# Earlier first-head start, reordered vector-engine head work, a skewed Gelu/rounding loop, and a per-batch expert gather handshake

A Trainium2 kernel in raw Bass, reviewed for correctness before it was run.

## The reference

~~~python
import numpy as np
import jax
import jax.numpy as jnp
def _softmax(x, axis=-1):
    return jax.nn.softmax(x, axis=axis)
def _gelu(x):
    return jax.nn.gelu(x, approximate=True)
def _silu(x):
    return jax.nn.silu(x)
def _sigmoid(x):
    return jax.nn.sigmoid(x)
def _layernorm(x, axis=-1, eps=1e-05):
    m = jnp.mean(x, axis=axis, keepdims=True)
    v = jnp.var(x, axis=axis, keepdims=True)
    return (x - m) / jnp.sqrt(v + eps)
def _scatter_add(tgt, idx, src, axis=0):
    return tgt.at[idx].add(src)
def _segment_sum(src, seg, n):
    return jax.ops.segment_sum(src, seg, n)
kernel_name = 'mk_seq_postln_d1_jaxref_r8_26aad3'
def setup_inputs(seed: int=0):
    np.random.seed(seed)
    _w = jnp.asarray
    def _L0_attn_setup():
        import jax, jax.numpy as jnp
        import numpy as np
        import math
        NUM_HEADS = 8
        D_HEAD = 128
        DEPTH = 1
        LAMBDA_INIT = 0.8 - 0.6 * math.exp(-0.3 * DEPTH)
        EPS = 1e-05
        key = jax.random.key(seed)
        ks = jax.random.split(key, 10)
        B, N, D = (2, 256, 128)
        s = 0.02
        return {'X': jax.random.normal(ks[0], (B, N, D), jnp.float32), 'Wq': jax.random.normal(ks[1], (2 * D_HEAD * NUM_HEADS, D), jnp.float32) * s, 'Wk': jax.random.normal(ks[2], (2 * D_HEAD * NUM_HEADS, D), jnp.float32) * s, 'Wv': jax.random.normal(ks[3], (2 * D_HEAD * NUM_HEADS, D), jnp.float32) * s, 'Wo': jax.random.normal(ks[4], (D, 2 * D_HEAD * NUM_HEADS), jnp.float32) * s, 'lambda_q1': jax.random.normal(ks[5], (NUM_HEADS, D_HEAD), jnp.float32) * 0.1, 'lambda_k1': jax.random.normal(ks[6], (NUM_HEADS, D_HEAD), jnp.float32) * 0.1, 'lambda_q2': jax.random.normal(ks[7], (NUM_HEADS, D_HEAD), jnp.float32) * 0.1, 'lambda_k2': jax.random.normal(ks[8], (NUM_HEADS, D_HEAD), jnp.float32) * 0.1, 'rms_scale': jnp.ones((2 * D_HEAD,), jnp.float32)}
    _L0_attn_in = _L0_attn_setup()
    def _L0_ffn_setup():
        import jax, jax.numpy as jnp
        import numpy as np
        NUM_EXPERTS = 8
        EXPERT_CAPACITY = 2.0
        key = jax.random.key(seed)
        k1, k2, k3, k4 = jax.random.split(key, 4)
        B, T, C, H, E = (4, 512, 128, 512, NUM_EXPERTS)
        x = jax.random.normal(k1, (B, T, C), jnp.float32)
        gate_w = jax.random.normal(k2, (C, E), jnp.float32) * 0.02
        w1 = jax.random.normal(k3, (E, C, H), jnp.float32) * 0.02
        w2 = jax.random.normal(k4, (E, H, C), jnp.float32) * 0.02
        return {'x': x, 'gate_w': gate_w, 'w1': w1, 'w2': w2}
    _L0_ffn_in = _L0_ffn_setup()
    _d = {'L0_attn_X': _L0_attn_in['X'], 'L0_attn_Wq': _L0_attn_in['Wq'], 'L0_attn_Wk': _L0_attn_in['Wk'], 'L0_attn_Wv': _L0_attn_in['Wv'], 'L0_attn_Wo': _L0_attn_in['Wo'], 'L0_attn_lambda_q1': _L0_attn_in['lambda_q1'], 'L0_attn_lambda_k1': _L0_attn_in['lambda_k1'], 'L0_attn_lambda_q2': _L0_attn_in['lambda_q2'], 'L0_attn_lambda_k2': _L0_attn_in['lambda_k2'], 'L0_attn_rms_scale': _L0_attn_in['rms_scale'], 'L0_ffn_gate_w': _L0_ffn_in['gate_w'], 'L0_ffn_w1': _L0_ffn_in['w1'], 'L0_ffn_w2': _L0_ffn_in['w2']}
    _x0 = _d['L0_attn_X']
    _d['L0_attn_X'] = jax.random.normal(jax.random.fold_in(jax.random.key(seed), 1), (2, 1024, 128), dtype=_x0.dtype)
    del _x0
    return _d
def reference(L0_attn_X, L0_attn_Wq, L0_attn_Wk, L0_attn_Wv, L0_attn_Wo, L0_attn_lambda_q1, L0_attn_lambda_k1, L0_attn_lambda_q2, L0_attn_lambda_k2, L0_attn_rms_scale, L0_ffn_gate_w, L0_ffn_w1, L0_ffn_w2):
    def _L0_attn_ref(X, Wq, Wk, Wv, Wo, lambda_q1, lambda_k1, lambda_q2, lambda_k2, rms_scale):
        import jax, jax.numpy as jnp
        import numpy as np
        import math
        NUM_HEADS = 8
        D_HEAD = 128
        DEPTH = 1
        LAMBDA_INIT = 0.8 - 0.6 * math.exp(-0.3 * DEPTH)
        EPS = 1e-05
        B, N, D = X.shape
        H, dh = (NUM_HEADS, D_HEAD)
        def proj(W):
            y = jnp.einsum('bnd,ed->bne', X, W)
            return y.reshape(B, N, H, 2 * dh).transpose(0, 2, 1, 3)
        Q = proj(Wq)
        K = proj(Wk)
        V = proj(Wv)
        Q1, Q2 = (Q[..., :dh], Q[..., dh:])
        K1, K2 = (K[..., :dh], K[..., dh:])
        lam1 = jnp.exp(jnp.sum(lambda_q1 * lambda_k1, axis=-1))
        lam2 = jnp.exp(jnp.sum(lambda_q2 * lambda_k2, axis=-1))
        lam = (lam1 - lam2 + LAMBDA_INIT)[None, :, None, None]
        scaling = 1.0 / math.sqrt(dh)
        A1 = jnp.einsum('bhqd,bhkd->bhqk', Q1, K1) * scaling
        A2 = jnp.einsum('bhqd,bhkd->bhqk', Q2, K2) * scaling
        attn = jax.nn.softmax(A1, axis=-1) - lam * jax.nn.softmax(A2, axis=-1)
        O = jnp.einsum('bhqk,bhkd->bhqd', attn, V)
        rms = jnp.sqrt(jnp.mean(O * O, axis=-1, keepdims=True) + EPS)
        O = O / rms * rms_scale
        O = O * (1.0 - LAMBDA_INIT)
        O = O.transpose(0, 2, 1, 3).reshape(B, N, H * 2 * dh)
        return jnp.einsum('bne,de->bnd', O, Wo)
    def _L0_ffn_ref(x, gate_w, w1, w2):
        import jax, jax.numpy as jnp
        import numpy as np
        NUM_EXPERTS = 8
        EXPERT_CAPACITY = 2.0
        B, T, C = x.shape
        E = gate_w.shape[1]
        cap = int(EXPERT_CAPACITY * T / E)
        scores = jnp.einsum('BTC,CE->BTE', x, gate_w)
        probs = jax.nn.softmax(scores, axis=-1)
        probs_et = jnp.transpose(probs, (0, 2, 1))
        top_p, top_idx = jax.lax.top_k(probs_et, cap)
        xin = jnp.take_along_axis(x[:, None, :, :], top_idx[..., None], axis=2)
        h = jax.nn.gelu(jnp.einsum('BElC,ECH->BElH', xin, w1), approximate=False)
        y = jnp.einsum('BElH,EHC->BElC', h, w2)
        y = y * top_p[..., None]
        b_idx = jnp.arange(B)[:, None, None]
        out = jnp.zeros((B, T, C), x.dtype).at[b_idx, top_idx].add(y)
        return out
    x = L0_attn_X
    x = _layernorm(x + _L0_attn_ref(x, L0_attn_Wq, L0_attn_Wk, L0_attn_Wv, L0_attn_Wo, L0_attn_lambda_q1, L0_attn_lambda_k1, L0_attn_lambda_q2, L0_attn_lambda_k2, L0_attn_rms_scale), axis=-1)
    x = _layernorm(x + _L0_ffn_ref(x, L0_ffn_gate_w, L0_ffn_w1, L0_ffn_w2), axis=-1)
    return x
_drawn_inputs = setup_inputs
def setup_inputs(seed=0):
    import zlib
    import numpy as np
    out = dict(_drawn_inputs(seed))
    spreads = {'L0_attn_rms_scale': (1.0, 0.2)}
    factors = {'L0_attn_lambda_k2': 3.025, 'L0_ffn_gate_w': 5.373, 'L0_ffn_w1': 4.805, 'L0_ffn_w2': 4.739}
    for name, (base, spread) in spreads.items():
        noise = np.random.default_rng([zlib.crc32(name.encode()), seed]).standard_normal(out[name].shape)
        drawn = base * np.exp(spread * noise) if base else spread * noise
        out[name] = jnp.asarray(drawn.astype(out[name].dtype))
    for name, factor in factors.items():
        out[name] = (out[name] * factor).astype(out[name].dtype)
    return out
~~~

## The kernel before

This version passed the check below.

Parts that the change does not touch are left out, as marked.

~~~python
import concourse.bass as bass
from concourse import mybir
from contextlib import ExitStack
import math
F32 = mybir.dt.float32
F32R = mybir.dt.float32r
I32 = mybir.dt.int32
ALU = mybir.AluOpType
ACT = mybir.ActivationFunctionType
AX = mybir.AxisListType
def need(eng, sem, value):
    if isinstance(value, int) and value <= 0:
        return
    eng.wait_ge(sem, value)
def build(nc, X, Wq, Wk, Wv, Wo, lq1, lk1, lq2, lk2, rms_scale, gate_w, w1, w2, out):
    B, N, D = X.shape
    H, DH = lq1.shape
    DV = 2 * DH
    E = gate_w.shape[1]
    F = w1.shape[2]
    P = 128
    QT = N // P
    KT = N // P
    TPH = B * QT
    GT = 4
    GPH = TPH // GT
    NC = 512
    NCH = N // NC
    CAP = int(2.0 * N / E)
    LAMBDA_INIT = 0.8 - 0.6 * math.exp(-0.3)
    SCALE = 1.0 / math.sqrt(DH)
    EPS = 1e-5
    WWN = DV + D
    FT = F // P
    FD = FT // 2
    CT = CAP // P
    SL = B * CAP
    assert CAP % P == 0 and SL == NC
    R = B * E
    REP = P // R
    LB = REP.bit_length() - 1
    LEVELS = 30 // LB
    LAG_T = 1
    LAG_U = 6
    LAG_O = 10
    LAG_Y = 11
    AT_QB, AT_WT, AT_WP, AT_M, AT_QA = (1, 2), 4, 6, 9, (11, 13)
    AT_WW = 10
    ctx = ExitStack()
    with ctx:
        def sb(name, shape, dt=F32):
            return ctx.enter_context(nc.sbuf_tensor(name, shape, dt))
        def ps(name, shape, dt=F32):
            return ctx.enter_context(nc.psum_tensor(name, shape, dt))
        def sem(name):
            return ctx.enter_context(nc.semaphore(name))
# ... lines 57 to 151 left out
        w_dram = nc.dram_tensor("w_dram", (R, N), F32).ap()
        slot_dram = nc.dram_tensor("slot_dram", (R, N), F32).ap()
# ... lines 154 to 312 left out
        def _(pool):
# ... lines 314 to 325 left out
            def slot(h, i, first, last, tail):
# ... lines 327 to 343 left out
                if exists(h, r, first) and r < TPH:
# ... lines 345 to 352 left out
                    src = at32[:, par, :].rearrange("p (k q) -> p k q", q=P)
                    pool.tensor_scalar(at_hi[:, g, :, c], src, 1.0, 0.0, ALU.mult, ALU.add).then_inc(at_hi_done, 1)
                    pool.wait_ge(at_hi_done, tt + 1)
                    pool.tensor_tensor(at_lo[:, g, :, c], src, at_hi[:, g, :, c].bitcast(F32),
                                       ALU.subtract).then_inc(at_split, 1)
            heads(pool, slot)
            def ln_factors(n):
# ... lines 360 to 371 left out
            for n, (buf, pat, mult) in enumerate((
# ... lines 373 to 375 left out
                pool.affine_select(out=buf, in_=buf, compare_op=ALU.is_ge, fill=0.0, base=0, pattern=pat,
                                   channel_multiplier=mult).then_inc(sel_ready, 1)
                pool.wait_ge(sel_ready, 6 + 2 * n)
                pool.affine_select(out=buf, in_=buf, compare_op=ALU.is_ge, fill=0.0, base=REP - 1,
                                   pattern=[[-a, c] for a, c in pat], channel_multiplier=-mult).then_inc(sel_ready, 1)
            pool.iota(slot_row_i[:, :], pattern=[[1, CAP]], base=1, channel_multiplier=0).then_inc(sel_ready, 1)
            pool.iota(slot_col_i[:, :], pattern=[[P, CT]], base=1, channel_multiplier=1).then_inc(sel_ready, 1)
            for n in range(B):
                ln_factors(n)
            for b in range(B):
                s = slice(b * QT, (b + 1) * QT)
                pool.wait_ge(x1_hi_done, b + 1)
                pool.tensor_tensor(x1_lo[:, s, :], x1[:, s, :], x1_hi[:, s, :].bitcast(F32),
                                   ALU.subtract).then_inc(x1_split, 1)
            def w_lower(raw, hi, lo, hi_done, split, e):
                pool.wait_ge(hi_done, e + 1)
                pool.tensor_tensor(lo, raw.rearrange("p (f c) -> p f c", c=P), hi.bitcast(F32),
                                  ALU.subtract).then_inc(split, 1)
            w_lower(w1_raw, w1_hi, w1_lo, w1_hi_done, w1_split, 0)
            w_lower(w2_raw, w2_hi, w2_lo, w2_hi_done, w2_split, 0)
            def add_out(e):
                for k in range(B * NCH):
# ... lines 398 to 400 left out
                    pool.tensor_tensor(acc_t[:, c], acc_t[:, c], prod[:, k % 2, :], ALU.add).then_inc(acc_added, 1)
            def ffn(e, first, tail):
                if not tail:
                    for f in range(FD, FT):
                        pool.wait_ge(g_hi_done, FT * e + f + 1)
                        pool.tensor_tensor(g_lo[:, f, :], gelu[:, f, :], g_hi[:, f, :].bitcast(F32),
                                           ALU.subtract).then_inc(g_split_p, 1)
                    if not is_at(e, E - 1):
                        w_lower(w1_raw, w1_hi, w1_lo, w1_hi_done, w1_split, e + 1)
# ... lines 410 to 417 left out
        def _(act):
            for b in range(B):
                act.wait_ge(xt_ready, b + 1)
                act.activation(xt_hi[:, b * N:(b + 1) * N], ring[b][:, :], ACT.Copy).then_inc(xt_hi_done, 1)
            def q_round(h, which, maps=(0, 1)):
                for m in maps:
                    b = 1 if which == "b" else 0
                    for c in range(NCH):
                        cols = slice(c * NC, (c + 1) * NC)
                        act.wait_ge(q_ready, NCH * q_index(h, which, m) + c + 1)
                        act.activation(q_hi[:, b, m, cols], ring[m][:, cols], ACT.Copy).then_inc(q_hi_done, 1)
            q_round(0, "a")
            act.wait_ge(lam_sum, 2)
            act.activation(lam_s[:, 2:4], lam_s[:, 0:2], ACT.Exp).then_inc(lam_exp, 1)
            def slot(h, i, first, last, tail):
                t = TPH * h + i
                def q_rounds(m):
# ... lines 435 to 439 left out
                if r % GT == 0 and exists(h, r, first) and r < TPH:
                    g = GPH * h + r // GT
                    need(act, u_ready, g + 1)
                    need(act, o_ready, GT * g)
                    act.activation(u_hi[:, :], u_ps[:, :], ACT.Copy).then_inc(u_hi_done, 1)
                if not tail:
                    par = i % 2
# ... lines 447 to 456 left out
                if exists(h, r, first) and r < TPH:
                    tt = t - LAG_T
                    act.wait_ge(t_ready, tt + 1)
                    need(act, at_split, tt - 1)
                    act.activation(at32[:, r % 2, :], t_ps[:, :], ACT.Copy).then_inc(t_copied, 1)
                q_rounds(1)
                r = i - LAG_O
# ... lines 464 to 478 left out
            for b in range(B):
                act.wait_ge(x1t_ready, b + 1)
                act.activation(acc_t[:, b * N:(b + 1) * N], ring[b][:, :], ACT.Copy).then_inc(x1t_copied, 1)
            for b in range(B):
                s = slice(b * QT, (b + 1) * QT)
                act.activation(x1_hi[:, s, :], x1[:, s, :], ACT.Copy).then_inc(x1_hi_done, 1)
            act.wait_ge(gate_step, 2)
            act.activation(pr[:, :, :], pr[:, :, :], ACT.Exp).then_inc(gate_exp, 1)
            act.activation(gelu_first[:, :], eps_c[:, :], ACT.Gelu).then_inc(ticked, 1)
            def w_round(raw, hi, came, used, hi_done, e):
                act.wait_ge(came, 16 * (e + 1))
                if not is_at(e, 0):
                    act.wait_ge(*used)
                act.activation(hi, raw.rearrange("p (f c) -> p f c", c=P), ACT.Copy).then_inc(hi_done, 1)
            def xs_copy(e):
                for part, (dst, src) in enumerate(((xs_hi, u_ps), (xs_lo, o_ps))):
                    act.wait_ge(xs_ready, 2 * e + part + 1)
                    if part == 0 and not is_at(e, 0):
                        act.wait_ge(up_ready, FT * e)
                    act.activation(dst[:, :], src[:, :], ACT.Copy).then_inc(xs_copied, 1)
            w_round(w1_raw, w1_hi, w1_in, None, w1_hi_done, 0)
            w_round(w2_raw, w2_hi, w2_in, None, w2_hi_done, 0)
            xs_copy(0)
            def ffn(e, first, tail):
                if tail:
                    return
                for f in range(FT):
                    n = FT * e + f
                    act.wait_ge(up_ready, n + 1)
                    if f < FD:
                        need(act, g_split, FD * (e - 1) + f + 1)
                    else:
                        need(act, g_split_p, (FT - FD) * (e - 1) + f - FD + 1)
                    act.activation(gelu[:, f, :], ring[0][:, (f % 2) * SL:(f % 2 + 1) * SL],
                                   ACT.Gelu).then_inc(gelu_ready, 1)
                    act.wait_ge(gelu_ready, n + 1)
                    need(act, down_ready, e)
                    act.activation(g_hi[:, f, :], gelu[:, f, :], ACT.Copy).then_inc(g_hi_done, 1)
                if not is_at(e, E - 1):
                    w_round(w1_raw, w1_hi, w1_in, (up_ready, FT * (e + 1)), w1_hi_done, e + 1)
                    xs_copy(e + 1)
                act.wait_ge(down_ready, e + 1)
                need(act, y_ready, e)
                act.activation(yt, t_ps[:, 0:SL], ACT.Copy).then_inc(yt_copied, 1)
                if not is_at(e, E - 1):
                    w_round(w2_raw, w2_hi, w2_in, (down_ready, e + 1), w2_hi_done, e + 1)
                act.wait_ge(y_ready, e + 1)
                need(act, out_ready, B * NCH * e)
                act.activation(y_hi, t_ps[:, NC:NC + SL].rearrange("p (s d) -> p s d", d=D),
                               ACT.Copy).then_inc(y_hi_done, 1)
            experts(act, ffn)
            for b in range(B):
                act.wait_ge(back_ready, b + 1)
                act.activation(x1[:, b * QT:(b + 1) * QT, :], ring[b][:, :].rearrange("p (t d) -> p t d", d=D),
                               ACT.Copy).then_inc(back_copied, 1)
            for n in range(B, 2 * B):
                ln_squares(n)
        @block.vector
        def _(dve):
# ... lines 538 to 541 left out
            for b in range(B):
                c = slice(b * N, (b + 1) * N)
                dve.wait_ge(xt_hi_done, b + 1)
                dve.tensor_tensor(xt_lo[:, c], ring[b][:, :], xt_hi[:, c].bitcast(F32),
                                  ALU.subtract).then_inc(xt_split, 1)
            def m_parts(h):
                dve.wait_ge(m_ready, h + 1)
                src = ring[0][:, 0:2 * D].rearrange("p (m d) -> p m d", m=2)
                dve.tensor_scalar(m_hi[:, :, :], src, SCALE, None, ALU.mult).then_inc(m_hi_done, 1)
                dve.wait_ge(m_hi_done, h + 1)
                dve.scalar_tensor_tensor(out=m_lo[:, :, :], in0=src, scalar=SCALE, in1=m_hi[:, :, :].bitcast(F32),
                                         op0=ALU.mult, op1=ALU.subtract).then_inc(m_split, 1)
            def q_parts(h, which, maps=(0, 1)):
                for m in maps:
                    b = 1 if which == "b" else 0
                    for c in range(NCH):
                        cols = slice(c * NC, (c + 1) * NC)
                        dve.wait_ge(q_hi_done, NCH * q_index(h, which, m) + c + 1)
                        dve.tensor_tensor(q_lo[:, b, m, cols], ring[m][:, cols], q_hi[:, b, m, cols].bitcast(F32),
                                          ALU.subtract).then_inc(q_split, 1)
            m_parts(0)
            q_parts(0, "a")
            dve.wait_ge(lam_in_s, 64)
            for n in range(2):
                dve.tensor_tensor(lam_pr[:, n, :], lam_in[:, 2 * n, :], lam_in[:, 2 * n + 1, :],
                                  ALU.mult).then_inc(lam_prod, 1)
            for n in range(2):
                dve.wait_ge(lam_prod, n + 1)
                dve.reduce_sum(lam_s[:, n:n + 1], lam_pr[:, n, :], AX.X).then_inc(lam_sum, 1)
            dve.wait_ge(lam_exp, 1)
            dve.tensor_tensor(lam_s[:, 0:1], lam_s[:, 3:4], lam_s[:, 2:3], ALU.subtract).then_inc(lam_sum, 1)
            dve.wait_ge(lam_sum, 3)
            dve.tensor_scalar(lam_s[:, 1:2], lam_s[:, 0:1], -LAMBDA_INIT, None, ALU.add).then_inc(lam_sum, 1)
            dve.wait_ge(lam_sum, 4)
            dve.wait_ge(const_ready, 5)
            dve.tensor_scalar(lam_d[:, :], ident[0:H, 0:H], lam_s[:, 1:2], None, ALU.mult).then_inc(lam_diag, 1)
            dve.wait_ge(lam_ps, 1)
            dve.tensor_copy(neglam[:, :], o_ps[:, 0:H]).then_inc(lam_ready, 1)
            dve.wait_ge(rms_in, 16)
            dve.tensor_scalar(rms_c[:, :], rms_raw[:, :], (1.0 - LAMBDA_INIT) * math.sqrt(DV), None, ALU.mult).then_inc(rms_ready, 1)
            dve.wait_ge(rms_ready, 1)
            dve.wait_ge(lam_ready, 1)
            def slot(h, i, first, last, tail):
                t = TPH * h + i
                par = i % 2
                if i == 0:
                    need(dve, coef_ready, t)
                    dve.tensor_copy(neglam_h[:, :], neglam[:, bass.ds(h, 1)]).then_inc(lam_head, 1)
                def row_max(m):
                    dve.wait_ge(scores_ready, 2 * t + m + 1)
                    need(dve, prob_ready, 2 * (t - 2) + m + 1)
                    dve.tensor_reduce(negmax[:, par, m:m + 1], ring[m][:, :], axis=AX.X, op=ALU.max,
                                      negate=True).then_inc(negmax_ready, 1)
                if not tail:
                    row_max(0)
                if not tail and i == AT_WW:
                    dve.wait_ge(wp_split, h + 1)
                    need(dve, o_ready, t - AT_WW)
                    dve.tensor_copy(ww_hi[:, :], wwn_hi[:, :].bitcast(F32)).then_inc(ww_installed, 1)
                    dve.tensor_copy(ww_lo[:, :], wwn_lo[:, :].bitcast(F32)).then_inc(ww_installed, 1)
                r = i - LAG_O
                if r % GT == 0 and exists(h, r, first) and r < TPH:
                    g = GPH * h + r // GT
                    dve.wait_ge(u_hi_done, g + 1)
                    dve.tensor_tensor(u_lo[:, :], u_ps[:, :], u_hi[:, :].bitcast(F32),
                                      ALU.subtract).then_inc(u_split, 1)
                if not tail:
                    row_max(1)
                r = i - LAG_Y
                if exists(h, r, first) and r < TPH:
                    tt = t - LAG_Y
                    dve.wait_ge(fac_ready, tt + 1)
                    dst = xres[:, r % TPH, :]
                    dve.scalar_tensor_tensor(out=dst, in0=o_ps[:, DV:WWN], scalar=fac[:, r % 2:r % 2 + 1],
                                             in1=dst, op0=ALU.mult, op1=ALU.add).then_inc(y_added, 1)
                def q_lower(m):
                    if not tail and i == AT_QB[m]:
                        q_parts(h, "b", (m,))
                    if not last and i == AT_QA[m]:
                        q_parts(h + 1, "a", (m,))
                q_lower(0)
                if not last and i == AT_M:
                    m_parts(h + 1)
                if not tail and i == AT_WP:
                    dve.wait_ge(wp_ready, h + 1)
                    dve.tensor_copy(wwn_hi[:, DV:WWN], ring[0][:, 0:D]).then_inc(wp_hi_done, 1)
                    dve.wait_ge(wp_hi_done, h + 1)
                    dve.tensor_tensor(wwn_lo[:, DV:WWN], ring[0][:, 0:D], wwn_hi[:, DV:WWN].bitcast(F32),
                                      ALU.subtract).then_inc(wp_split, 1)
                if not tail:
                    dve.wait_ge(prob_ready, 2 * t + 2)
                    if i == 0:
                        dve.wait_ge(lam_head, h + 1)
                    dve.reciprocal(rs2[:, par:par + 1], psum2[:, par:par + 1]).then_inc(rs2_ready, 1)
                    dve.wait_ge(rs2_ready, t + 1)
                    dve.tensor_scalar(coef[:, par:par + 1], rs2[:, par:par + 1], psum1[:, i:i + 1],
                                      neglam_h[:, :], ALU.mult, ALU.mult).then_inc(coef_ready, 1)
                    dve.wait_ge(coef_ready, t + 1)
                    need(dve, t_ready, t - 1)
                    dve.scalar_tensor_tensor(out=attn[:, par, :], in0=prob[:, par, 1, :],
                                             scalar=coef[:, par:par + 1], in1=prob[:, par, 0, :],
                                             op0=ALU.mult, op1=ALU.add).then_inc(attn_ready, 1)
                q_lower(1)
                if not tail and i == AT_WT:
                    dve.wait_ge(wt_ready, h + 1)
                    need(dve, ww_installed, 2 * h)
                    dve.tensor_copy(wwn_hi[:, 0:DV], ring[1][:, 0:DV]).then_inc(wt_hi_done, 1)
                    dve.wait_ge(wt_hi_done, h + 1)
                    dve.tensor_tensor(wwn_lo[:, 0:DV], ring[1][:, 0:DV], wwn_hi[:, 0:DV].bitcast(F32),
                                      ALU.subtract).then_inc(wt_split, 1)
                    for m in range(2):
                        dve.tensor_scalar(wot_s[:, m, :], ring[1][:, NC + m * D:NC + (m + 1) * D],
                                          rms_c[:, m:m + 1], None, ALU.mult).then_inc(wt_split, 1)
            heads(dve, slot)
            def layer_norm(n):
                b = n % B
                s = slice(b * QT, (b + 1) * QT)
                rows_n = x1[:, s, :]
                def wide(a):
                    return a.unsqueeze(2).broadcast_to([P, QT, D])
                dve.reduce_sum(stat[:, 0, s], rows_n, AX.X).then_inc(ln_sum, 1)
                dve.wait_ge(ln_sum, n + 1)
                dve.tensor_scalar(stat[:, 3, s], stat[:, 0, s], 1.0 / D, None, ALU.mult).then_inc(ln_mean, 1)
                dve.wait_ge(ln_mean, n + 1)
                dve.tensor_tensor(rows_n, rows_n, wide(stat[:, 3, s]), ALU.subtract).then_inc(ln_cent, 1)
            def layer_norm_sums(n):
                s = slice((n % B) * QT, (n % B + 1) * QT)
                dve.wait_ge(ln_sq, n + 1)
                dve.reduce_sum(stat[:, 1, s], sq[:, s, :], AX.X).then_inc(ln_ssq, 1)
            def layer_norm_end(n):
                s = slice((n % B) * QT, (n % B + 1) * QT)
                dve.wait_ge(ln_fac, n + 1)
                dve.scalar_tensor_tensor(out=x1[:, s, :], in0=x1[:, s, :], scalar=math.sqrt(D),
                                         in1=stat[:, 2, s].unsqueeze(2).broadcast_to([P, QT, D]),
                                         op0=ALU.mult, op1=ALU.mult).then_inc(ln_done, 1)
            def norms(n0):
                for n in range(n0, n0 + B):
# ... lines 679 to 693 left out
            dve.wait_ge(gate_step, 1)
            dve.tensor_tensor(pv, lg, over_e(pst[:, 0, :]), ALU.subtract).then_inc(gate_step, 1)
            dve.wait_ge(gate_exp, 1)
            dve.reduce_sum(pst[:, 1, :], pv, AX.X).then_inc(gate_step, 1)
            dve.wait_ge(gate_step, 3)
            dve.reciprocal(pst[:, 2, :], pst[:, 1, :]).then_inc(gate_step, 1)
            dve.wait_ge(gate_step, 4)
            dve.tensor_tensor(pv, pv, over_e(pst[:, 2, :]), ALU.mult).then_inc(gate_step, 1)
            dve.wait_ge(prows_ready, 1)
            dve.tensor_copy(p_rows, t_ps[0:R, :]).then_inc(prows_copied, 1)
# ... lines 704 to 706 left out
            dve.tensor_copy(slot_row[:, :], slot_row_i[:, :]).then_inc(slot_tok_copied, 1)
            dve.tensor_copy(slot_col[:, :], slot_col_i[:, :]).then_inc(slot_tok_copied, 1)
            dve.tensor_scalar(jcur[:, :], jcur[:, :], REP - 1, LB * (LEVELS - 1), ALU.bitwise_and,
                              ALU.logical_shift_left).then_inc(next_ready, 1)
            dve.wait_ge(rows_copied, 1)
            with dve.Fori(0, LEVELS) as lv:
# ... lines 713 to 719 left out
                dve.wait_ge(cnt_ready, lv + 1)
                dve.tensor_scalar(hit[:, :], cnt[:, :], CAP - 0.5, None, ALU.is_ge).then_inc(hit_ready, 1)
                dve.wait_ge(votes_ready, lv + 1)
                dve.tensor_scalar(step[:, :], u_ps[:, 0:1], -1.0, pw[:, :], ALU.add,
                                  ALU.mult).then_inc(step_ready, 1)
                dve.wait_ge(step_ready, lv + 1)
                dve.tensor_tensor(base[:, :], base[:, :], step[:, :], ALU.bitwise_or).then_inc(next_ready, 1)
                dve.tensor_scalar(pw[:, :], pw[:, :], 1.0 / REP, None, ALU.mult).then_inc(next_ready, 1)
            dve.wait_ge(next_ready, 1 + 3 * LEVELS)
            thr = base[:, :].bitcast(F32)
            dve.tensor_scalar(tie, rows, thr, None, ALU.is_gt, ALU.add, accum_out=cnt_gt[:, :]).then_inc(tie_step, 1)
            dve.wait_ge(tie_step, 1)
            dve.tensor_scalar(free_n[:, :], cnt_gt[:, :], -1.0, float(CAP), ALU.mult, ALU.add).then_inc(tie_step, 1)
            dve.tensor_scalar(tie, rows, thr, None, ALU.is_equal).then_inc(tie_step, 1)
            dve.wait_ge(tie_step, 3)
            dve.tensor_tensor_scan(cum, tie, tie, 0.0, ALU.add, ALU.max).then_inc(tie_step, 1)
            dve.wait_ge(tie_step, 4)
            dve.scalar_tensor_tensor(out=tie, in0=cum, scalar=free_n[:, :], in1=tie, op0=ALU.is_gt,
                                     op1=ALU.mult).then_inc(tie_step, 1)
            dve.wait_ge(tie_step, 5)
            dve.scalar_tensor_tensor(out=tie, in0=rows, scalar=thr, in1=tie, op0=ALU.is_ge,
                                     op1=ALU.subtract).then_inc(tie_step, 1)
            dve.wait_ge(tie_step, 6)
            dve.tensor_tensor_scan(cum, tie, tie, 0.0, ALU.add, ALU.max).then_inc(tie_step, 1)
            dve.wait_ge(tie_step, 7)
            dve.tensor_tensor(cum, cum, tie, ALU.mult).then_inc(tie_step, 1)
            def gather_ones(e):
                if not is_at(e, 0):
                    dve.wait_ge(xs_ready, 2 * e)
                need(dve, gat_ready, 2 * e)
                dve.tensor_copy(slot_e[:, :, :].rearrange("p t (b a) -> p t b a", a=1),
                                slot_tok[:, :, :].rearrange("p t (b e) -> p t b e", e=E)[:, :, :, bass.ds(e, 1)]
                                ).then_inc(slot_e_ready, 1)
                dve.wait_ge(slot_e_ready, e + 1)
                for b in range(B):
                    for j in range(QT):
                        last_c = dve.tensor_scalar(gat[:, b, j, :], slot_row[:, :], slot_e[:, j, b:b + 1], None,
                                                   ALU.is_equal)
                    last_c.then_inc(gat_ready, 1)
            def scatter_ones(e):
                for b in range(B):
                    dve.wait_ge(slots_in[b], 16 * (e + 1))
                    need(dve, out_ready, B * NCH * (e - 1) + NCH * (b + 1))
                    dve.tensor_copy(tick[:, b:b + 1], slot_col[:, 0:1]).then_inc(ticked, 1)
                    for j in range(CT):
                        last_c = dve.tensor_scalar(sca[:, b, j, :], slot_of[:, b * N:(b + 1) * N],
                                                   slot_col[:, j:j + 1], None, ALU.is_equal)
                    last_c.then_inc(sca_ready, 1)
            def weighted(e):
                for k in range(B * NCH):
# ... lines 770 to 774 left out
                    dve.tensor_tensor(prod[:, k % 2, :], ring[1][:, (k % 2) * NC:(k % 2 + 1) * NC],
                                      weights[:, k * NC:(k + 1) * NC], ALU.mult).then_inc(prod_ready, 1)
            dve.wait_ge(slot_tok_ready, 1)
            dve.tensor_copy(slot_tok[:, :, :], t_ps[:, :].rearrange("p (t r j) -> p t r j", r=R, j=REP)[:, :, :, 0]
# ... lines 779 to 781 left out
            gather_ones(1)
            def ffn(e, first, tail):
                if not tail:
                    for f in range(FD):
                        dve.wait_ge(g_hi_done, FT * e + f + 1)
                        dve.tensor_tensor(g_lo[:, f, :], gelu[:, f, :], g_hi[:, f, :].bitcast(F32),
                                          ALU.subtract).then_inc(g_split, 1)
                    if not is_at(e, E - 2) and not is_at(e, E - 1):
                        gather_ones(e + 2)
                if not first:
                    weighted(e - 1)
                if not tail:
                    dve.wait_ge(y_hi_done, e + 1)
                    dve.tensor_tensor(y_lo, t_ps[:, NC:NC + SL].rearrange("p (s d) -> p s d", d=D),
                                      y_hi.bitcast(F32), ALU.subtract).then_inc(y_split, 1)
                    scatter_ones(e)
            experts(dve, ffn)
            norms(B)
        @block.tensor
        def _(pe):
            pe.wait_ge(const_ready, 5)
            for b in range(B):
# ... lines 804 to 806 left out
                last_t.then_inc(xt_ready, 1)
            def three(dst, a_hi, a_lo, b_hi, b_lo, start=True, stop=True):
                pe.matmul(dst, a_hi, b_hi, start=start, stop=False)
                pe.matmul(dst, a_hi, b_lo, start=False, stop=False)
# ... lines 811 to 817 left out
            def q_product(h, which, maps=(0, 1)):
                b = 1 if which == "b" else 0
                for m in maps:
                    for c in range(NCH):
                        cols = slice(b * N + c * NC, b * N + (c + 1) * NC)
                        three(ring[m][:, c * NC:(c + 1) * NC], m_hi[:, m, :], m_lo[:, m, :],
                              xt_hi[:, cols], xt_lo[:, cols]).then_inc(q_ready, 1)
            pe.wait_ge(xt_split, 1)
            m_product(0)
            pe.wait_ge(xt_split, 2)
            pe.wait_ge(m_split, 1)
            q_product(0, "a")
            pe.wait_ge(lam_diag, 1)
            pe.matmul(o_ps[:, 0:H], ones[0:H, :], lam_d[:, :], start=True, stop=True).then_inc(lam_ps, 1)
            pe.wait_ge(xk_split, B)
            pe.wait_ge(lam_ready, 1)
            def slot(h, i, first, last, tail):
                t = TPH * h + i
                if not tail:
                    b, qt = i // QT, i % QT
                    q = slice(qt * P, (qt + 1) * P)
                    for m in range(2):
                        need(pe, prob_ready, 2 * (t - 1) + m + 1)
                        if i == AT_M + 1 and m == 0 and not last:
                            pe.wait_ge(m_split, h + 2)
                        if i == AT_WT + 1 and m == 1:
                            pe.wait_ge(wt_split, 3 * (h + 1))
                        if i == AT_WP + 1 and m == 0:
                            pe.wait_ge(wp_split, h + 1)
                        if i == 0:
                            pe.wait_ge(q_split, NCH * (q_index(h, "a", m) + 1))
                        if i == QT:
                            pe.wait_ge(q_split, NCH * (q_index(h, "b", m) + 1))
                        for c in range(NCH):
                            if i == AT_QB[m] + 1:
                                pe.wait_ge(q_split, NCH * q_index(h, "b", m) + c + 1)
                            if i == AT_QA[m] + 1 and not last:
                                pe.wait_ge(q_split, NCH * q_index(h + 1, "a", m) + c + 1)
                            cols = slice(b * N + c * NC, b * N + (c + 1) * NC)
                            last_s = three(ring[m][:, c * NC:(c + 1) * NC], q_hi[:, b, m, q], q_lo[:, b, m, q],
                                           xt_hi[:, cols], xt_lo[:, cols])
                        last_s.then_inc(scores_ready, 1)
                r = i - LAG_T
                if exists(h, r, first) and r < TPH:
                    tt = t - LAG_T
                    pe.wait_ge(attn_ready, tt + 1)
                    need(pe, t_copied, tt)
                    for k in range(KT):
                        last_t = pe.transpose(t_ps[:, k * P:(k + 1) * P], attn[:, r % 2, k * P:(k + 1) * P],
                                              ident[:, :])
                    last_t.then_inc(t_ready, 1)
                r = i - LAG_U
                if exists(h, r, first) and r < TPH:
                    g, j = GPH * h + r // GT, r % GT
                    b, gb = (r % TPH) // QT, (r // GT) % 2
                    if j == 0:
                        pe.wait_ge(at_split, GT * (g + 1))
                        need(pe, u_split, g)
                    per = KT // GT
                    for k in range(j * per, (j + 1) * per):
                        last_u = three(u_ps[:, :], xk_hi[:, b * KT + k, :], xk_lo[:, b * KT + k, :],
                                       at_hi[:, gb, k, :], at_lo[:, gb, k, :],
                                       start=(k == 0), stop=(k == KT - 1))
                    if j == GT - 1:
                        last_u.then_inc(u_ready, 1)
                put_in = [i == AT_QB[0] and not tail, i == AT_QA[0] and not last, i == AT_WP and not tail,
                          i == AT_M and not last]
                if any(put_in):
# ... lines 886 to 898 left out
                if exists(h, r, first) and r < TPH:
# ... lines 900 to 903 left out
                    if r == 0:
                        pe.wait_ge(ww_installed, 2 * (h + 1))
                    need(pe, y_added, tt)
                    q = slice(j * P, (j + 1) * P)
                    three(o_ps[:, 0:WWN], u_hi[:, q], u_lo[:, q], ww_hi[:, :], ww_lo[:, :]).then_inc(o_ready, 1)
                put_in = [i == AT_QB[1] and not tail, i == AT_QA[1] and not last, i == AT_WT and not tail]
                if any(put_in):
# ... lines 911 to 915 left out
                if put_in[2]:
# ... lines 917 to 919 left out
                    for m in range(2):
                        last_w = pe.transpose(ring[1][:, NC + m * P:NC + (m + 1) * P], wo_s[:, m * P:(m + 1) * P],
                                              ident[:, :])
                    last_w.then_inc(wt_ready, 1)
            heads(pe, slot)
            for b in range(B):
# ... lines 926 to 943 left out
            for c in range(NCH):
                last_r = pe.matmul(t_ps[:, c * NC:(c + 1) * NC], sel[:, :], p_rows[:, c * NC:(c + 1) * NC],
                                   start=True, stop=True)
            last_r.then_inc(rows_ready, 1)
            with pe.Fori(0, LEVELS) as lv:
                pe.wait_ge(hit_ready, lv + 1)
                pe.matmul(u_ps[:, 0:1], grp[:, :], hit[:, :], start=True, stop=True).then_inc(votes_ready, 1)
            pe.wait_ge(tie_step, 8)
            for j in range(QT):
                last_t = pe.transpose(t_ps[:, j * P:(j + 1) * P], cum[:, j * P:(j + 1) * P], ident[:, :])
            last_t.then_inc(slot_tok_ready, 1)
            def gather(e):
                for part, (dst, src) in enumerate(((u_ps, x1_hi), (o_ps, x1_lo))):
                    for b in range(B):
                        if part == 0:
                            pe.wait_ge(gat_ready, 2 * e + b + 1)
                        if b == 0 and not is_at(e, 0):
                            pe.wait_ge(xs_copied, 2 * e)
                        for j in range(QT):
                            last_x = pe.matmul(dst[:, b * CAP:(b + 1) * CAP], src[:, b * QT + j, :],
                                               gat[:, b, j, :], start=(j == 0), stop=(j == QT - 1))
                    last_x.then_inc(xs_ready, 1)
            def up(e):
                pe.wait_ge(w1_split, e + 1)
                pe.wait_ge(xs_copied, 2 * (e + 1))
                for f in range(FT):
                    need(pe, gelu_ready, FT * e + f - 1)
                    three(ring[0][:, (f % 2) * SL:(f % 2 + 1) * SL], w1_hi[:, f, :], w1_lo[:, f, :],
                          xs_hi[:, :], xs_lo[:, :]).then_inc(up_ready, 1)
            def down(e):
                pe.wait_ge(w2_split, e + 1)
                need(pe, yt_copied, e)
                for f in range(FT):
                    if f < FD:
                        pe.wait_ge(g_split, FD * e + f + 1)
                    else:
                        pe.wait_ge(g_split_p, (FT - FD) * e + f - FD + 1)
                    last_d = three(t_ps[:, 0:SL], w2_hi[:, f, :], w2_lo[:, f, :], g_hi[:, f, :], g_lo[:, f, :],
                                   start=(f == 0), stop=(f == FT - 1))
                last_d.then_inc(down_ready, 1)
            def y_slots(e):
                pe.wait_ge(yt_copied, e + 1)
# ... lines 986 to 1004 left out
            gather(0)
            def ffn(e, first, tail):
                if not tail:
                    up(e)
# ... lines 1009 to 1022 left out
_INS = ["L0_attn_X", "L0_attn_Wq", "L0_attn_Wk", "L0_attn_Wv", "L0_attn_Wo", "L0_attn_lambda_q1",
        "L0_attn_lambda_k1", "L0_attn_lambda_q2", "L0_attn_lambda_k2", "L0_attn_rms_scale",
        "L0_ffn_gate_w", "L0_ffn_w1", "L0_ffn_w2"]
def kernel(**inputs):
# ... lines 1027 to 1031 left out
    for name in _INS:
        a = np.ascontiguousarray(inputs[name])
        arrays[f"in_{name}"] = a
        args.append(nc.dram_tensor(f"in_{name}", a.shape, mybir.dt.from_np(a.dtype), kind="ExternalInput").ap())
    shape = inputs["L0_attn_X"].shape
    out = nc.dram_tensor("out_x", shape, F32, kind="ExternalOutput").ap()
# ... lines 1038 to 1041 left out
~~~

## The change

The change removes waits from the critical path of the attention heads and the expert loop. The lambda broadcast and the `xk_split` wait move to where they are first needed, and the `AT_WT` weight split runs before the softmax combination. ScalarE issues the next Gelu before rounding the previous one, so the self-wait on `gelu_ready` is hidden. The gather is batch-major, so VectorE can rebuild the one-hot matrix of batch 0 while TensorE still gathers batch 1.

~~~diff
--- before.py
+++ after.py
@@ -491,9 +491,9 @@
                     act.wait_ge(*used)
                 act.activation(hi, raw.rearrange("p (f c) -> p f c", c=P), ACT.Copy).then_inc(hi_done, 1)
             def xs_copy(e):
                 for part, (dst, src) in enumerate(((xs_hi, u_ps), (xs_lo, o_ps))):
-                    act.wait_ge(xs_ready, 2 * e + part + 1)
+                    act.wait_ge(xs_ready, 2 * (e + 1))
                     if part == 0 and not is_at(e, 0):
                         act.wait_ge(up_ready, FT * e)
                     act.activation(dst[:, :], src[:, :], ACT.Copy).then_inc(xs_copied, 1)
             w_round(w1_raw, w1_hi, w1_in, None, w1_hi_done, 0)
@@ -501,20 +501,21 @@
             xs_copy(0)
             def ffn(e, first, tail):
                 if tail:
                     return
-                for f in range(FT):
-                    n = FT * e + f
-                    act.wait_ge(up_ready, n + 1)
-                    if f < FD:
-                        need(act, g_split, FD * (e - 1) + f + 1)
-                    else:
-                        need(act, g_split_p, (FT - FD) * (e - 1) + f - FD + 1)
-                    act.activation(gelu[:, f, :], ring[0][:, (f % 2) * SL:(f % 2 + 1) * SL],
-                                   ACT.Gelu).then_inc(gelu_ready, 1)
-                    act.wait_ge(gelu_ready, n + 1)
-                    need(act, down_ready, e)
-                    act.activation(g_hi[:, f, :], gelu[:, f, :], ACT.Copy).then_inc(g_hi_done, 1)
+                for f in range(FT + 1):
+                    if f < FT:
+                        act.wait_ge(up_ready, FT * e + f + 1)
+                        if f < FD:
+                            need(act, g_split, FD * (e - 1) + f + 1)
+                        else:
+                            need(act, g_split_p, (FT - FD) * (e - 1) + f - FD + 1)
+                        act.activation(gelu[:, f, :], ring[0][:, (f % 2) * SL:(f % 2 + 1) * SL],
+                                       ACT.Gelu).then_inc(gelu_ready, 1)
+                    if f > 0:
+                        act.wait_ge(gelu_ready, FT * e + f)
+                        need(act, down_ready, e)
+                        act.activation(g_hi[:, f - 1, :], gelu[:, f - 1, :], ACT.Copy).then_inc(g_hi_done, 1)
                 if not is_at(e, E - 1):
                     w_round(w1_raw, w1_hi, w1_in, (up_ready, FT * (e + 1)), w1_hi_done, e + 1)
                     xs_copy(e + 1)
                 act.wait_ge(down_ready, e + 1)
@@ -574,20 +575,16 @@
             dve.tensor_scalar(lam_s[:, 1:2], lam_s[:, 0:1], -LAMBDA_INIT, None, ALU.add).then_inc(lam_sum, 1)
             dve.wait_ge(lam_sum, 4)
             dve.wait_ge(const_ready, 5)
             dve.tensor_scalar(lam_d[:, :], ident[0:H, 0:H], lam_s[:, 1:2], None, ALU.mult).then_inc(lam_diag, 1)
-            dve.wait_ge(lam_ps, 1)
-            dve.tensor_copy(neglam[:, :], o_ps[:, 0:H]).then_inc(lam_ready, 1)
-            dve.wait_ge(rms_in, 16)
-            dve.tensor_scalar(rms_c[:, :], rms_raw[:, :], (1.0 - LAMBDA_INIT) * math.sqrt(DV), None, ALU.mult).then_inc(rms_ready, 1)
-            dve.wait_ge(rms_ready, 1)
-            dve.wait_ge(lam_ready, 1)
             def slot(h, i, first, last, tail):
                 t = TPH * h + i
                 par = i % 2
-                if i == 0:
+                def head_lambda():
                     need(dve, coef_ready, t)
                     dve.tensor_copy(neglam_h[:, :], neglam[:, bass.ds(h, 1)]).then_inc(lam_head, 1)
+                if i == 0 and not first:
+                    head_lambda()
                 def row_max(m):
                     dve.wait_ge(scores_ready, 2 * t + m + 1)
                     need(dve, prob_ready, 2 * (t - 2) + m + 1)
                     dve.tensor_reduce(negmax[:, par, m:m + 1], ring[m][:, :], axis=AX.X, op=ALU.max,
@@ -606,8 +603,17 @@
                     dve.tensor_tensor(u_lo[:, :], u_ps[:, :], u_hi[:, :].bitcast(F32),
                                       ALU.subtract).then_inc(u_split, 1)
                 if not tail:
                     row_max(1)
+                if first and i == 0:
+                    dve.wait_ge(lam_ps, 1)
+                    dve.tensor_copy(neglam[:, :], o_ps[:, 0:H]).then_inc(lam_ready, 1)
+                    dve.wait_ge(rms_in, 16)
+                    dve.tensor_scalar(rms_c[:, :], rms_raw[:, :], (1.0 - LAMBDA_INIT) * math.sqrt(DV), None,
+                                      ALU.mult).then_inc(rms_ready, 1)
+                    dve.wait_ge(rms_ready, 1)
+                    dve.wait_ge(lam_ready, 1)
+                    head_lambda()
                 r = i - LAG_Y
                 if exists(h, r, first) and r < TPH:
                     tt = t - LAG_Y
                     dve.wait_ge(fac_ready, tt + 1)
@@ -627,8 +633,18 @@
                     dve.tensor_copy(wwn_hi[:, DV:WWN], ring[0][:, 0:D]).then_inc(wp_hi_done, 1)
                     dve.wait_ge(wp_hi_done, h + 1)
                     dve.tensor_tensor(wwn_lo[:, DV:WWN], ring[0][:, 0:D], wwn_hi[:, DV:WWN].bitcast(F32),
                                       ALU.subtract).then_inc(wp_split, 1)
+                if not tail and i == AT_WT:
+                    dve.wait_ge(wt_ready, h + 1)
+                    need(dve, ww_installed, 2 * h)
+                    dve.tensor_copy(wwn_hi[:, 0:DV], ring[1][:, 0:DV]).then_inc(wt_hi_done, 1)
+                    dve.wait_ge(wt_hi_done, h + 1)
+                    dve.tensor_tensor(wwn_lo[:, 0:DV], ring[1][:, 0:DV], wwn_hi[:, 0:DV].bitcast(F32),
+                                      ALU.subtract).then_inc(wt_split, 1)
+                    for m in range(2):
+                        dve.tensor_scalar(wot_s[:, m, :], ring[1][:, NC + m * D:NC + (m + 1) * D],
+                                          rms_c[:, m:m + 1], None, ALU.mult).then_inc(wt_split, 1)
                 if not tail:
                     dve.wait_ge(prob_ready, 2 * t + 2)
                     if i == 0:
                         dve.wait_ge(lam_head, h + 1)
@@ -641,18 +657,8 @@
                     dve.scalar_tensor_tensor(out=attn[:, par, :], in0=prob[:, par, 1, :],
                                              scalar=coef[:, par:par + 1], in1=prob[:, par, 0, :],
                                              op0=ALU.mult, op1=ALU.add).then_inc(attn_ready, 1)
                 q_lower(1)
-                if not tail and i == AT_WT:
-                    dve.wait_ge(wt_ready, h + 1)
-                    need(dve, ww_installed, 2 * h)
-                    dve.tensor_copy(wwn_hi[:, 0:DV], ring[1][:, 0:DV]).then_inc(wt_hi_done, 1)
-                    dve.wait_ge(wt_hi_done, h + 1)
-                    dve.tensor_tensor(wwn_lo[:, 0:DV], ring[1][:, 0:DV], wwn_hi[:, 0:DV].bitcast(F32),
-                                      ALU.subtract).then_inc(wt_split, 1)
-                    for m in range(2):
-                        dve.tensor_scalar(wot_s[:, m, :], ring[1][:, NC + m * D:NC + (m + 1) * D],
-                                          rms_c[:, m:m + 1], None, ALU.mult).then_inc(wt_split, 1)
             heads(dve, slot)
             def layer_norm(n):
                 b = n % B
                 s = slice(b * QT, (b + 1) * QT)
@@ -743,16 +749,17 @@
             dve.tensor_tensor_scan(cum, tie, tie, 0.0, ALU.add, ALU.max).then_inc(tie_step, 1)
             dve.wait_ge(tie_step, 7)
             dve.tensor_tensor(cum, cum, tie, ALU.mult).then_inc(tie_step, 1)
             def gather_ones(e):
-                if not is_at(e, 0):
-                    dve.wait_ge(xs_ready, 2 * e)
                 need(dve, gat_ready, 2 * e)
                 dve.tensor_copy(slot_e[:, :, :].rearrange("p t (b a) -> p t b a", a=1),
                                 slot_tok[:, :, :].rearrange("p t (b e) -> p t b e", e=E)[:, :, :, bass.ds(e, 1)]
                                 ).then_inc(slot_e_ready, 1)
                 dve.wait_ge(slot_e_ready, e + 1)
                 for b in range(B):
+                    if not is_at(e, 0):
+                        dve.wait_ge(xs_ready, 2 * (e - 1) + b + 1)
+                        dve.tensor_copy(tick[:, b:b + 1], slot_col[:, 0:1]).then_inc(ticked, 1)
                     for j in range(QT):
                         last_c = dve.tensor_scalar(gat[:, b, j, :], slot_row[:, :], slot_e[:, j, b:b + 1], None,
                                                    ALU.is_equal)
                     last_c.then_inc(gat_ready, 1)
@@ -826,12 +833,8 @@
             m_product(0)
             pe.wait_ge(xt_split, 2)
             pe.wait_ge(m_split, 1)
             q_product(0, "a")
-            pe.wait_ge(lam_diag, 1)
-            pe.matmul(o_ps[:, 0:H], ones[0:H, :], lam_d[:, :], start=True, stop=True).then_inc(lam_ps, 1)
-            pe.wait_ge(xk_split, B)
-            pe.wait_ge(lam_ready, 1)
             def slot(h, i, first, last, tail):
                 t = TPH * h + i
                 if not tail:
                     b, qt = i // QT, i % QT
@@ -856,8 +859,11 @@
                             cols = slice(b * N + c * NC, b * N + (c + 1) * NC)
                             last_s = three(ring[m][:, c * NC:(c + 1) * NC], q_hi[:, b, m, q], q_lo[:, b, m, q],
                                            xt_hi[:, cols], xt_lo[:, cols])
                         last_s.then_inc(scores_ready, 1)
+                if first and i == 0:
+                    pe.wait_ge(lam_diag, 1)
+                    pe.matmul(o_ps[:, 0:H], ones[0:H, :], lam_d[:, :], start=True, stop=True).then_inc(lam_ps, 1)
                 r = i - LAG_T
                 if exists(h, r, first) and r < TPH:
                     tt = t - LAG_T
                     pe.wait_ge(attn_ready, tt + 1)
@@ -869,8 +875,10 @@
                 r = i - LAG_U
                 if exists(h, r, first) and r < TPH:
                     g, j = GPH * h + r // GT, r % GT
                     b, gb = (r % TPH) // QT, (r // GT) % 2
+                    if first and r == 0:
+                        pe.wait_ge(xk_split, B)
                     if j == 0:
                         pe.wait_ge(at_split, GT * (g + 1))
                         need(pe, u_split, g)
                     per = KT // GT
@@ -952,13 +960,12 @@
             for j in range(QT):
                 last_t = pe.transpose(t_ps[:, j * P:(j + 1) * P], cum[:, j * P:(j + 1) * P], ident[:, :])
             last_t.then_inc(slot_tok_ready, 1)
             def gather(e):
-                for part, (dst, src) in enumerate(((u_ps, x1_hi), (o_ps, x1_lo))):
-                    for b in range(B):
-                        if part == 0:
-                            pe.wait_ge(gat_ready, 2 * e + b + 1)
-                        if b == 0 and not is_at(e, 0):
+                for b in range(B):
+                    pe.wait_ge(gat_ready, 2 * e + b + 1)
+                    for part, (dst, src) in enumerate(((u_ps, x1_hi), (o_ps, x1_lo))):
+                        if b == 0 and part == 0 and not is_at(e, 0):
                             pe.wait_ge(xs_copied, 2 * e)
                         for j in range(QT):
                             last_x = pe.matmul(dst[:, b * CAP:(b + 1) * CAP], src[:, b * QT + j, :],
                                                gat[:, b, j, :], start=(j == 0), stop=(j == QT - 1))
~~~

## The check

The check is the build for the chip, then a run in the instruction-level simulator with its race detector on. The run must end, and the outputs must be finite and agree with the reference within bounds. The ways it can end:

A. it passes
B. a data race: two accesses to the same memory (SBUF, PSUM or DRAM) that nothing orders, a PSUM bank conflict among them
C. a semaphore race: a wait that different increments can meet, or an increment or clear that is not ordered with a wait and can change what the wait sees
D. deadlock or hang: instructions wait on each other for ever, whether the build finds the cycle, the simulator stops, or the run times out
E. NaN or inf turns up in an output or on the way
F. wrong values: finite, but they differ from the reference by more than the check allows
G. a read of memory that was never written or still holds another tile's data, or an access out of bounds
H. the build refuses the kernel: no space, an operand or instruction that the hardware rules do not allow, or a check of the builder such as low-precision accumulation
I. the chip stops the program with an error

## The review, before the run

Sizes: TPH=16, QT=8, E=8, FT=4, FD=2, CAP=256, SL=512, B·NCH=4.

**Gather handshake.** `last_x.then_inc(xs_ready, 1)` now sits in the batch loop. `xs_ready` therefore reaches 2e+b+1 when both parts of batch b are done.
- `gather_ones(e)` waits `2 * (e - 1) + b + 1` before rewriting `gat[:, b]`, which matches.
- `xs_copy` waits `2 * (e + 1)` for both parts, which is needed because both banks are complete only after b=1.
- PE waits `xs_copied, 2 * e` once, before its first write, and that covers `u_ps` and `o_ps`.
- Per the Trainium skill's PSUM page, a starting matmul clears a bank's flags but not its data. The b=1 start therefore leaves the finished b=0 columns intact.
- `slot_e` is now rewritten before the `xs_ready` wait. Only DVE reads it, and `need(dve, gat_ready, 2 * e)` covers that.

**Gelu skew.** The rounding of f-1 waits `gelu_ready >= FT*e+f`, which is exactly the increment of Gelu f-1. PE's `gelu_ready, FT*e+f-1` still protects each half of `ring[0]`. Up f=1 needs no rounding result, so no cycle appears. The trip f=FT rounds the last slice, so `g_hi_done` still rises by 4 per expert.

**Lambda move.** PE runs the scores, then waits `lam_diag`, then increments `lam_ps`. DVE runs both row maxima before waiting `lam_ps`, so there is no cycle. The next write of `o_ps` is at i=10 behind `ww_installed`, which follows the `neglam` copy in DVE order. `lam_ready`, `rms_ready` and `lam_head` are still waited before use.

**`xk_split`.** It is waited at i=6, before the first visible use of `xk_hi` and `xk_lo`. Later `xres` updates follow through `o_ready` and `fac_ready`.

**`AT_WT` move.** At i=4 `wt_ready` should depend on scores and `prob_ready`, not on `attn(t)`. DVE's `y_added` precedes the block. `wt_split` still rises by 3 per head.

**Tick buffer: least trust.** `gather_ones` now writes `tick[:, b:b+1]`, the same columns that `scatter_ones` writes. Nothing waits on `ticked`. The order must come from another wait between the two DVE writes.
- Scatter(e) to gather(e+3): `slot_e_ready` is incremented after scatter(e) and waited before the gather ticks. Ordered.
- Gather(1) to gather(2): `need(gat_ready, 4)` covers it.
- Gather(e+2) to scatter(e), e≥1: `weighted(e-1)` lies between. The two-slot `prod` should make its k=2 trip wait for Pool's k=0 add, which follows a `prod_ready` increment issued after the ticks. Ordered, assuming that hidden wait.
- Gather(2) to scatter(0), in `ffn(0)`: `if not first` skips `weighted`. The remaining waits are `xs_ready >= 4` in the b=1 trip and `y_hi_done >= 1`, whose visible chains reach only `g_split` and `gat_ready` 4, and `slots_in[b] >= 16`, a DMA. `out_ready` has value -4+2(b+1) ≤ 0, so `need` drops it. The gather(2) ticks are released by `gat_ready` 5 and 6, which DVE has not observed. No visible semaphore orders these two writes.

The code guards same-engine hazards elsewhere: `act.wait_ge(gelu_ready, ...)` for read after write, and `need(dve, coef_ready, t)` for write after read. The separate column per b also suggests that two unordered tick writes matter. The skill's Vector engine page says the drain between two instructions does not make a same-engine read after write safe. It does not say this of write after write, so the verdict depends on whether the detector accepts program order for two VectorE writes. The value is never read, so the numbers cannot change.

**Numerics and build.** Operands and arithmetic are unchanged, and no new buffer is allocated. `slot_col` is written well before the new read.

Chances: A 0.41, B 0.48, C 0.02, D 0.04, E 0.01, F 0.02, G 0.01, H 0.01, I 0.00.

Forecast: B

## The result

The version failed with a data race.

~~~text
RaceCondition: Single-core race (core 0)
WRITE(tick) without proper synchronization with prior op WRITE(tick) which is DVE instruction #1104, but this WRITE is only synchronized with DVE instructions through #1103.
Prior Instruction I-3550 : DVE TensorCopy wait:S[xs_ready]>=3 out=[dt.float32@tick_set:[[2, 128], [1, 1]]] in=[dt.float32@slot_col_set:[[2, 128], [1, 1]]]  update:S[ticked]++1
Current Instruction I-3572 : DVE TensorCopy wait:S[slots_in0]>=16 out=[dt.float32@tick_set:[[2, 128], [1, 1]]] in=[dt.float32@slot_col_set:[[2, 128], [1, 1]]]  update:S[ticked]++1
~~~

## The repair

A later version passed the same check. Against the failing version:

~~~diff
--- before.py
+++ after.py
@@ -744,27 +744,25 @@
                                      op1=ALU.mult).then_inc(tie_step, 1)
             dve.wait_ge(tie_step, 5)
             dve.scalar_tensor_tensor(out=tie, in0=rows, scalar=thr, in1=tie, op0=ALU.is_ge,
                                      op1=ALU.subtract).then_inc(tie_step, 1)
             dve.wait_ge(tie_step, 6)
             dve.tensor_tensor_scan(cum, tie, tie, 0.0, ALU.add, ALU.max).then_inc(tie_step, 1)
             dve.wait_ge(tie_step, 7)
             dve.tensor_tensor(cum, cum, tie, ALU.mult).then_inc(tie_step, 1)
             def gather_ones(e):
-                need(dve, gat_ready, 2 * e)
-                dve.tensor_copy(slot_e[:, :, :].rearrange("p t (b a) -> p t b a", a=1),
-                                slot_tok[:, :, :].rearrange("p t (b e) -> p t b e", e=E)[:, :, :, bass.ds(e, 1)]
-                                ).then_inc(slot_e_ready, 1)
-                dve.wait_ge(slot_e_ready, e + 1)
                 for b in range(B):
                     if not is_at(e, 0):
+                        dve.wait_ge(gat_ready, 2 * (e - 1) + b + 1)
                         dve.wait_ge(xs_ready, 2 * (e - 1) + b + 1)
-                        dve.tensor_copy(tick[:, b:b + 1], slot_col[:, 0:1]).then_inc(ticked, 1)
+                    dve.tensor_copy(slot_e[:, :, b:b + 1], slot_tok[:, :, bass.ds(b * E + e, 1)]
+                                    ).then_inc(slot_e_ready, 1)
+                    dve.wait_ge(slot_e_ready, 2 * e + b + 1)
                     for j in range(QT):
                         last_c = dve.tensor_scalar(gat[:, b, j, :], slot_row[:, :], slot_e[:, j, b:b + 1], None,
                                                    ALU.is_equal)
                     last_c.then_inc(gat_ready, 1)
             def scatter_ones(e):
                 for b in range(B):
                     dve.wait_ge(slots_in[b], 16 * (e + 1))
                     need(dve, out_ready, B * NCH * (e - 1) + NCH * (b + 1))
                     dve.tensor_copy(tick[:, b:b + 1], slot_col[:, 0:1]).then_inc(ticked, 1)
~~~

## Why

**The fault.** The change gives the scratch tile `tick` a second writer. Before it, the visible writer of `tick` in the expert loop was `scatter_ones`. Now `gather_ones` also runs `dve.tensor_copy(tick[:, b:b + 1], slot_col[:, 0:1]).then_inc(ticked, 1)` after its new per-batch wait on `xs_ready`. Both write the same columns, and no visible line waits on `ticked`.

**Which two writes.** The prior instruction waits `S[xs_ready]>=3`. The line is `dve.wait_ge(xs_ready, 2 * (e - 1) + b + 1)`, and e=2, b=0 is the trip that gives 3. The current instruction waits `S[slots_in0]>=16`. The line is `dve.wait_ge(slots_in[b], 16 * (e + 1))`, which gives e=0, b=0. So the pair is `gather_ones(2)` and `scatter_ones(0)`, both for batch 0, and both run in the `ffn(0)` trip on VectorE.

**Why nothing orders them.** In code order, `ffn(0)` runs `gather_ones(e + 2)`, skips `weighted` because of `if not first`, waits for `y_hi_done`, writes `y_lo` and then calls `scatter_ones(0)`. After the `gather_ones(2)` tick, VectorE waits on these:
- `xs_ready` 4, which TensorE raises when gather(1) ends. Of the `gat_ready` increments, that gather needed those up to 4, which came before the tick.
- `y_hi_done` 1, whose visible chain goes back through the down product to `g_split`, raised earlier in `ffn(0)`.
- `slots_in[0]` 16, a DMA completion.
- `out_ready` with value 4·(0−1)+2·1 = −2 at b=0, which `need` drops.

An increment issued after the tick, such as `gat_ready` 5, is never waited for before the second write. The last VectorE work known to be complete is the `slot_e` copy, waited through `slot_e_ready`. That copy stands directly before the tick, which fits "synchronized with DVE instructions through #1103" against a prior #1104. Program order on one engine did not satisfy the detector.

**The repair.** It deletes the tick from `gather_ones`. `scatter_ones` becomes the only visible writer in the loop again, so this pair no longer exists. That is a cure and does not merely quiet the report.

The other repair lines keep the handshake sound without the tick. The whole-tile `slot_e` copy becomes one copy per batch column, placed after the `xs_ready` wait. `dve.wait_ge(gat_ready, 2 * (e - 1) + b + 1)` replaces `need(dve, gat_ready, 2 * e)`. It protects column b of `slot_e` from being overwritten while expert e−1's comparisons read it. `slot_e_ready` now rises by 2 per expert, hence the wait `2 * e + b + 1`.

The Gelu skew, the lambda and `xk_split` moves, the `AT_WT` move, the `xs_copy` wait and TensorE's batch-major gather are unchanged by the repair. They had no part in the failure.

**Not settled.** Only one report is printed. The b=1 pair is open by the same reading, since its `out_ready` value, 4·(0−1)+2·2 = 0, is also dropped.

Whether later trips were ordered depends on omitted lines of `weighted`. Why `gather_ones` needed a dummy copy at all is not shown either. A wait on `ticked` before the second write was not run; ScalarE also increments `ticked`, after its `gelu_first` activation, so a count on it would have to allow for that.

## On a chip

Harm on a chip looks unlikely: both writes copy the same `slot_col[:, 0:1]` into the same column, and no visible line reads `tick`, so either order leaves the same bytes. The Trainium skill's PSUM page also calls the VectorE queue strict FIFO. This rests on the code and that page; no chip run is shown, and a reader of `tick` in the omitted lines is not excluded.

## The review in hindsight

The review was right, and it named the exact pair. The deciding step was to list every pair of tick writes by trip instead of checking one steady-state trip: "Gather(2) to scatter(0), in `ffn(0)`: `if not first` skips `weighted`." It then worked out the remaining waits, found `out_ready` dropped as "-4+2(b+1) ≤ 0", and noted that `gat_ready` 5 and 6 had not been observed by VectorE. The tool's `xs_ready>=3` and `slots_in0>=16` are those two trips.

It left one question open, whether the detector accepts program order for two writes by VectorE, and the run answers no. Its clearing of the later trips rested on a hidden wait in `weighted`, which it said; the run neither confirms nor refutes that.

## What to carry to other kernels

When a change makes a second place write a dummy or scratch tile, list all pairs of writes and find the wait that orders each, even on one engine and even if the value is never read. This detector counted two VectorE writes in program order as a race. Check the first trip on its own: a `first` branch and a wait whose value is zero or negative can both vanish there, and take with them the ordering that later trips may have. Reusing a copy that is needed anyway, as the repair does, avoids the extra shared buffer.
